# Second expert layer: both token groups returned by accumulating scatter straight into the output

A Trainium2 kernel in raw Bass, reviewed for correctness before it was run.

## The reference

~~~python
import numpy as np
import jax
import jax.numpy as jnp
def _softmax(x, axis=-1):
    return jax.nn.softmax(x, axis=axis)
def _gelu(x):
    return jax.nn.gelu(x, approximate=True)
def _silu(x):
    return jax.nn.silu(x)
def _sigmoid(x):
    return jax.nn.sigmoid(x)
def _layernorm(x, axis=-1, eps=1e-05):
    m = jnp.mean(x, axis=axis, keepdims=True)
    v = jnp.var(x, axis=axis, keepdims=True)
    return (x - m) / jnp.sqrt(v + eps)
def _scatter_add(tgt, idx, src, axis=0):
    return tgt.at[idx].add(src)
def _segment_sum(src, seg, n):
    return jax.ops.segment_sum(src, seg, n)
kernel_name = 'mk_hybrid_d1_jaxref_r8_07c625'
def setup_inputs(seed: int=0):
    np.random.seed(seed)
    _w = jnp.asarray
    def _L0_attn_a_setup():
        import jax, jax.numpy as jnp
        import numpy as np
        B, M, D = (8, 256, 128)
        def _rope_tables(m, d):
            i = jnp.arange(d // 2, dtype=jnp.float32)
            theta = jnp.power(jnp.float32(10000.0), -2.0 * (i - 1.0) / d)
            ang = jnp.arange(m, dtype=jnp.float32)[:, None] * theta[None, :]
            return (jnp.cos(ang), jnp.sin(ang))
        def _rotate(t, cos, sin):
            te, to = (t[..., 0::2], t[..., 1::2])
            re = te * cos + to * sin
            ro = -te * sin + to * cos
            return jnp.stack([re, ro], axis=-1).reshape(t.shape)
        key = jax.random.key(seed)
        kx, kq, kk, kv = jax.random.split(key, 4)
        x = jax.random.normal(kx, (B, M, D), dtype=jnp.float32)
        wq = jax.random.normal(kq, (D, D), dtype=jnp.float32) * 0.02
        wk = jax.random.normal(kk, (D, D), dtype=jnp.float32) * 0.02
        wv = jax.random.normal(kv, (D, D), dtype=jnp.float32) * 0.02
        return {'x': x, 'wq': wq, 'wk': wk, 'wv': wv}
    _L0_attn_a_in = _L0_attn_a_setup()
    def _L0_attn_b_setup():
        import jax, jax.numpy as jnp
        import numpy as np
        import math
        B, T, C = (2, 256, 128)
        H, DK, DV = (16, 64, 64)
        key = jax.random.key(seed)
        ks = jax.random.split(key, 5)
        x = jax.random.normal(ks[0], (B, T, C), dtype=jnp.float32)
        w_q = jax.random.normal(ks[1], (H, DK, C), dtype=jnp.float32) / math.sqrt(C)
        w_k = jax.random.normal(ks[2], (H, DK, C), dtype=jnp.float32) / math.sqrt(C)
        w_v = jax.random.normal(ks[3], (H, DV, C), dtype=jnp.float32) / math.sqrt(C)
        w_o = jax.random.normal(ks[4], (H * DV, C), dtype=jnp.float32) / math.sqrt(C)
        return {'x': x, 'w_q': w_q, 'w_k': w_k, 'w_v': w_v, 'w_o': w_o}
    _L0_attn_b_in = _L0_attn_b_setup()
    def _L0_ffn_setup():
        import jax, jax.numpy as jnp
        import numpy as np
        B, S, D, F, E = (4, 256, 128, 512, 8)
        key = jax.random.key(seed)
        ks = jax.random.split(key, 7)
        s1 = 1.0 / np.sqrt(D)
        s2 = 1.0 / np.sqrt(F)
        x = jax.random.normal(ks[0], (B, S, D), dtype=jnp.float32)
        W1 = jax.random.uniform(ks[1], (E, D, F), jnp.float32, -s1, s1)
        b1 = jax.random.uniform(ks[2], (E, F), jnp.float32, -s1, s1)
        W2 = jax.random.uniform(ks[3], (E, F, D), jnp.float32, -s2, s2)
        b2 = jax.random.uniform(ks[4], (E, D), jnp.float32, -s2, s2)
        Wr = jax.random.uniform(ks[5], (D, E), jnp.float32, -s1, s1)
        br = jax.random.uniform(ks[6], (E,), jnp.float32, -s1, s1)
        return {'x': x, 'W1': W1, 'b1': b1, 'W2': W2, 'b2': b2, 'Wr': Wr, 'br': br}
    _L0_ffn_in = _L0_ffn_setup()
    _d = {'L0_attn_a_x': _L0_attn_a_in['x'], 'L0_attn_a_wq': _L0_attn_a_in['wq'], 'L0_attn_a_wk': _L0_attn_a_in['wk'], 'L0_attn_a_wv': _L0_attn_a_in['wv'], 'L0_attn_b_w_q': _L0_attn_b_in['w_q'], 'L0_attn_b_w_k': _L0_attn_b_in['w_k'], 'L0_attn_b_w_v': _L0_attn_b_in['w_v'], 'L0_attn_b_w_o': _L0_attn_b_in['w_o'], 'L0_ffn_W1': _L0_ffn_in['W1'], 'L0_ffn_b1': _L0_ffn_in['b1'], 'L0_ffn_W2': _L0_ffn_in['W2'], 'L0_ffn_b2': _L0_ffn_in['b2'], 'L0_ffn_Wr': _L0_ffn_in['Wr'], 'L0_ffn_br': _L0_ffn_in['br']}
    _x0 = _d['L0_attn_a_x']
    _d['L0_attn_a_x'] = jax.random.normal(jax.random.fold_in(jax.random.key(seed), 1), (16, 256, 128), dtype=_x0.dtype)
    del _x0
    return _d
def reference(L0_attn_a_x, L0_attn_a_wq, L0_attn_a_wk, L0_attn_a_wv, L0_attn_b_w_q, L0_attn_b_w_k, L0_attn_b_w_v, L0_attn_b_w_o, L0_ffn_W1, L0_ffn_b1, L0_ffn_W2, L0_ffn_b2, L0_ffn_Wr, L0_ffn_br):
    def _L0_attn_a_ref(x, wq, wk, wv):
        import jax, jax.numpy as jnp
        import numpy as np
        B, M, D = (8, 256, 128)
        def _rope_tables(m, d):
            i = jnp.arange(d // 2, dtype=jnp.float32)
            theta = jnp.power(jnp.float32(10000.0), -2.0 * (i - 1.0) / d)
            ang = jnp.arange(m, dtype=jnp.float32)[:, None] * theta[None, :]
            return (jnp.cos(ang), jnp.sin(ang))
        def _rotate(t, cos, sin):
            te, to = (t[..., 0::2], t[..., 1::2])
            re = te * cos + to * sin
            ro = -te * sin + to * cos
            return jnp.stack([re, ro], axis=-1).reshape(t.shape)
        b, m, d = x.shape
        q = x @ wq.T
        k = x @ wk.T
        v = x @ wv.T
        cos, sin = _rope_tables(m, d)
        qr = _rotate(q, cos, sin)
        kr = _rotate(k, cos, sin)
        scale = 1.0 / jnp.sqrt(jnp.float32(d))
        scores = jnp.einsum('bqd,bkd->bqk', qr, kr) * scale
        attn = jax.nn.softmax(scores, axis=-1)
        return jnp.einsum('bqk,bkd->bqd', attn, v)
    def _L0_attn_b_ref(x, w_q, w_k, w_v, w_o):
        import jax, jax.numpy as jnp
        import numpy as np
        import math
        B, T, C = (2, 256, 128)
        H, DK, DV = (16, 64, 64)
        dk = w_q.shape[1]
        q = jnp.einsum('ntc,hdc->nhtd', x, w_q)
        k = jnp.einsum('ntc,hdc->nhtd', x, w_k)
        v = jnp.einsum('ntc,hdc->nhtd', x, w_v)
        a = jnp.einsum('nhtd,nhsd->nhts', q, k) / jnp.sqrt(jnp.asarray(dk, x.dtype))
        t = a.shape[-1]
        mask = jnp.arange(t)[:, None] < jnp.arange(t)[None, :]
        a = jnp.where(mask[None, None], jnp.asarray(-jnp.inf, a.dtype), a)
        a = jax.nn.softmax(a, axis=-1)
        y = jnp.einsum('nhts,nhsd->nthd', a, v)
        y = y.reshape(y.shape[0], y.shape[1], -1)
        return y @ w_o
    def _L0_ffn_ref(x, W1, b1, W2, b2, Wr, br):
        import jax, jax.numpy as jnp
        import numpy as np
        B, S, D, F, E = (4, 256, 128, 512, 8)
        b, s, d = x.shape
        e = Wr.shape[1]
        logits = x @ Wr + br
        idx = jnp.argmax(logits, axis=-1)
        probs = jax.nn.softmax(logits, axis=-1)
        gates = jnp.take_along_axis(probs, idx[..., None], axis=-1)[..., 0]
        xf = x.reshape(-1, d)
        idxf = idx.reshape(-1)
        gf = gates.reshape(-1)
        out = jnp.zeros_like(xf)
        for ei in range(e):
            h = jax.nn.gelu(xf @ W1[ei] + b1[ei], approximate=False)
            y = h @ W2[ei] + b2[ei]
            mask = (idxf == ei).astype(xf.dtype)
            out = out + y * (gf * mask)[:, None]
        return out.reshape(b, s, d)
    x = L0_attn_a_x
    x = x + _L0_attn_a_ref(_layernorm(x, axis=-1), L0_attn_a_wq, L0_attn_a_wk, L0_attn_a_wv)
    x = x + _L0_ffn_ref(_layernorm(x, axis=-1), L0_ffn_W1, L0_ffn_b1, L0_ffn_W2, L0_ffn_b2, L0_ffn_Wr, L0_ffn_br)
    x = x + _L0_attn_b_ref(_layernorm(x, axis=-1), L0_attn_b_w_q, L0_attn_b_w_k, L0_attn_b_w_v, L0_attn_b_w_o)
    x = x + _L0_ffn_ref(_layernorm(x, axis=-1), L0_ffn_W1, L0_ffn_b1, L0_ffn_W2, L0_ffn_b2, L0_ffn_Wr, L0_ffn_br)
    return x
_drawn_inputs = setup_inputs
def setup_inputs(seed=0):
    import zlib
    import numpy as np
    out = dict(_drawn_inputs(seed))
    spreads = {}
    factors = {'L0_attn_a_wq': 8.0, 'L0_attn_a_wk': 8.0, 'L0_ffn_b1': 5.938, 'L0_ffn_b2': 4.257}
    for name, (base, spread) in spreads.items():
        noise = np.random.default_rng([zlib.crc32(name.encode()), seed]).standard_normal(out[name].shape)
        drawn = base * np.exp(spread * noise) if base else spread * noise
        out[name] = jnp.asarray(drawn.astype(out[name].dtype))
    for name, factor in factors.items():
        out[name] = (out[name] * factor).astype(out[name].dtype)
    return out
~~~

## The kernel before

This version passed the check below.

Parts that the change does not touch are left out, as marked.

~~~python
from contextlib import ExitStack
import numpy as np
import concourse.bass as bass
from concourse import mybir
F32 = mybir.dt.float32
F32R = mybir.dt.float32r
BF16 = mybir.dt.bfloat16
I32 = mybir.dt.int32
ALU = mybir.AluOpType
ACT = mybir.ActivationFunctionType
AX = mybir.AxisListType
P = 128
NB, M, D = 16, 256, 128
TPB = M // P
NT = NB * TPB
H, DK = 16, 64
NPAIR = H // 2
E, F = 8, 512
FC = F // P
GROUPS = 2
GBS = (7, 9, 8, 8)
GB0 = tuple(k % GROUPS * GBS[k - k % GROUPS] for k in range(4))
GTS = tuple(n * TPB for n in GBS)
GT0 = tuple(n * TPB for n in GB0)
NJS = tuple(n + E - 1 for n in GTS)
NJ0 = tuple(k % GROUPS * NJS[k - k % GROUPS] for k in range(4))
GT, NJ = max(GTS), max(NJS)
NL = NJS[0] + NJS[1]
DI = D + 2
NONE = NT * P
W1W = F + FC
W2W = FC * D + D
RING = 4
EPS = 1e-5
SCALE_A = float(1.0 / np.sqrt(np.float32(D)))
SCALE_B = float(1.0 / np.sqrt(np.float32(DK)))
MASKED, HIGHEST = -3.0e38, 3.4e38
LENT = NL - 4 - NJS[0]
XCHUNKS = ((0, 4), (4, None))
C_ID, C_UP, C_ONE = 0, P, 2 * P
C_ZERO, C_MASK = 3 * P, 4 * P
C_E8 = 5 * P
C_SCAN = C_E8 + E
C_TILE = C_SCAN + E * sum(GTS)
C_W = C_TILE + NJ * E
def one_pass(ap):
    return ap.bitcast(F32R)
def ds(i, n=1):
    return bass.ds(i, n)
def fixed(v):
    return isinstance(v, int)
def wait(eng, sem, value):
    if not fixed(value) or value > 0:
        eng.wait_ge(sem, value)
def peeled(body, first, last, n=2):
    for s in range(first, last):
        body(s, s % n)
QUADS = NPAIR // 2
S_BANKS, T_BANK, QK_BANK, OUT_BANK, V_BANK = (0, 1, 2, 3), 4, 5, 6, 7
ONCE_BANK = S_BANKS[1]
# ... lines 61 to 71 left out
def build(nc, ids, x, wqk_a, wv_a, rope, w_q, w_k, wv_b, w_o, W1, b1t, W2, b2, Wr, br, cst, out):
    ctx = ExitStack()
    with ctx:
        def sb(name, shape, dt=F32):
            return ctx.enter_context(nc.sbuf_tensor(name, shape, dt))
        def sem(name):
            return ctx.enter_context(nc.semaphore(name))
        xs_dram = [nc.dram_tensor(f"xs_dram{k}", [P * NJS[k], DI], F32, kind="Internal").ap() for k in range(4)]
        yt_dram = [nc.dram_tensor(f"yt_dram{k}", [NONE + P * NJ, D], F32, kind="Internal").ap() for k in range(4)]
        X = sb("X", [P, NT, D])
        idle = sb("idle", [P, 512], BF16)
        CST = sb("CST", [P, C_W])
# ... lines 84 to 88 left out
        WQK = sb("WQK", [P, 4, D])
        WVA = sb("WVA", [P, D])
        ROPE = sb("ROPE", [P, 2, 2 * M])
        WQKh, WQKl = (sb(n, [P, 2, H * DK]) for n in ("WQKh", "WQKl"))
        WVBh, WVBl = (sb(n, [P, H * DK]) for n in ("WVBh", "WVBl"))
        WO = sb("WO", [P, NPAIR, D])
        W1S = sb("W1S", [P, E, W1W])
        W2S = sb("W2S", [P, E, W2W])
        WRS = sb("WRS", [P, E])
        BRS = sb("BRS", [P, E])
        LN = {}
# ... lines 100 to 107 left out
        TOK = sb("TOK", [P, NT, DI])
        XY = sb("XY", [P, NL, DI])
        lent = XY[:, NL - 20:NL, :].rearrange("p j d -> p (j d)")
        xs1 = sb("xs1", [P, 2, D])
        w1b1 = sb("w1b1", [P, 2, W1W])
# ... lines 113 to 127 left out
        WQKB = yT[:, 0].rearrange("p a m -> p (a m)").rearrange("p (a c) -> p a c", a=2)
        WVB = pb.rearrange("p a b -> p (a b)")[:, 0:H * DK]
# ... lines 130 to 133 left out
        LG = sb("LG", [P, NT, E])
        IDS = sb("IDS", [P, NT + NJ], I32)
        POS = sb("POS", [P, NT], I32)
        TE = sb("TE", [P, NL], I32)
# ... lines 138 to 159 left out
        PS = ctx.enter_context(nc.psum_tensor("PS", [P, 8, 512], F32))
        s_cst, s_x0, s_x1, s_x2, s_wa, s_wb, s_wr, s_w1, s_w2, s_xs0 = (
            sem(n) for n in ("cst_in", "x_first_in", "x_second_in", "x_rest_in", "w_attn_a_in", "w_attn_b_in", "w_router_in",
                             "w1_in", "w2_in", "xs_zeroed"))
        s_castb, s_half, s_zero, s_idle = sem("consts_cast"), sem("half_set"), sem("zeros_set"), sem("idle_set")
        (a_xT_ps, a_xT, a_qk_ps, a_qks, a_sin, a_rot, a_rope, a_v_ps, a_v, a_scores, a_max, a_nb, a_exp, a_rinv, a_pT_ps, a_pT,
         a_out_ps, a_x) = (sem("a_" + n) for n in (
             "xT_ps", "xT", "qk_ps", "qks", "sin", "rot", "rope", "v_ps", "v", "scores", "max", "nb", "exp", "rinv", "pT_ps", "pT",
             "out_ps", "x"))
        r_xT_ps, r_xT, r_lg_ps, r_lg = (sem("r_" + n) for n in ("xT_ps", "xT", "lg_ps", "lg"))
        s_nbF = sem("lnF_shift")
        r_step, r_exp, r_pre_ps = (sem("r_" + n) for n in ("step", "exp", "pre_ps"))
        scattered = [sem(f"scattered{k}") for k in range(4)]
        gathered = [sem(f"gathered{k}") for k in range(4)]
        s_base, f_plain = sem("base_stored"), sem("f_plain")
        s_ids = sem("numbers_in")
        xs_in = [[sem(f"xs_in{k}_{c}") for c in range(len(XCHUNKS))] for k in range(4)]
        returned, lent_returned = [sem(f"returned{k}") for k in range(4)], sem("lent_returned")
        f_in, f_xT_ps, f_xT, f_w, f_h_ps, f_gelu, f_y_ps, f_y = (
            sem("f_" + n) for n in ("in", "xT_ps", "xT", "w", "h_ps", "gelu", "y_ps", "y"))
        b_wh, b_wl = (sem(n) for n in ("b_wh", "b_wl"))
        b_comb, b_xT_ps, b_xT, b_xl, b_v_ps, b_v, b_out_ps, b_x = (
            sem("b_" + n) for n in ("comb", "xT_ps", "xT", "xl", "v_ps", "v", "out_ps", "x"))
        b_qk_ps, b_qk, b_s_ps, b_nb, b_exp, b_rinv, b_p, b_pT_ps, b_pT, b_av, b_y = (
            sem("b_h" + n) for n in ("qk_ps", "qk", "s_ps", "nb", "exp", "rinv", "p", "pT_ps", "pT", "av", "y"))
        dve_waited, pool_waited = sem("dve_waited"), sem("pool_waited")
        x_done, s_out = sem("x_done"), sem("out_stored")
        block = ctx.enter_context(nc.Block())
        @block.sync
        def _(sp):
            xv = x.rearrange("b (t p) d -> p (b t) d", p=P)
            ov = out.rearrange("b (t p) d -> p (b t) d", p=P)
            def store(q0, q1):
                for q in range(q0, q1):
                    sp.wait_ge(x_done, q + 1)
                    sp.dma_start(ov[:, 4 * q:4 * q + 4, :], X[:, 4 * q:4 * q + 4, :]).then_inc(s_out, 16)
            sp.dma_start(X[:, 0:4, :], xv[:, 0:4, :]).then_inc(s_x0, 16)
            sp.dma_start(CST[:, :], cst).then_inc(s_cst, 16)
            sp.dma_start(IDS[:, :], ids).then_inc(s_ids, 16)
            sp.dma_start(WQK[:, :, :], wqk_a).then_inc(s_wa, 16)
            sp.dma_start(ROPE[:, :, :], rope).then_inc(s_wa, 16)
            sp.dma_start(X[:, 4:8, :], xv[:, 4:8, :]).then_inc(s_x1, 16)
            sp.dma_start(WVA[:, :], wv_a).then_inc(s_wa, 16)
            sp.dma_start(WRS[:, :], Wr).then_inc(s_wr, 16)
            sp.dma_start(BRS[:, :], br.rearrange("(a e) -> a e", a=1).to_broadcast([P, E])).then_inc(s_wr, 16)
            sp.dma_start(X[:, 8:NT, :], xv[:, 8:NT, :]).then_inc(s_x2, 16)
            sp.wait_ge(s_zero, 4)
            for k in range(4):
                sp.dma_start(xs_dram[k].rearrange("(p j) d -> p j d", p=P), XY[:, 0:NJS[k], :]).then_inc(s_xs0, 16)
            sp.dma_start(W1S[:, :, 0:F], W1.rearrange("e d f -> d e f")).then_inc(s_w1, 16)
            sp.dma_start(W1S[:, :, F:W1W], b1t).then_inc(s_w1, 16)
            for c in range(FC):
                sp.dma_start(W2S[:, :, c * D:(c + 1) * D],
                             W2[:, c * P:(c + 1) * P, :].rearrange("e p d -> p e d")).then_inc(s_w2, 16)
            sp.dma_start(W2S[:, :, FC * D:W2W], b2.rearrange("(a e) d -> a e d", a=1).to_broadcast([P, E, D])
                         ).then_inc(s_w2, 16)
            sp.dma_start(WQKB[:, 0, :], w_q).then_inc(s_wb, 16)
            sp.dma_start(WQKB[:, 1, :], w_k).then_inc(s_wb, 16)
            sp.dma_start(WVB, wv_b).then_inc(s_wb, 16)
            sp.dma_start(WO[:, :, :], w_o.rearrange("(a p) d -> p a d", p=P)).then_inc(s_wb, 16)
            for k in range(4):
                xsv = xs_dram[k].rearrange("(p j) d -> p j d", p=P)
                sp.wait_ge(scattered[k], 16 * GTS[k])
                for c, (j0, j1) in enumerate(XCHUNKS):
                    j1 = NJS[k] if j1 is None else j1
                    sp.dma_start(XY[:, NJ0[k] + j0:NJ0[k] + j1, :], xsv[:, j0:j1, :]).then_inc(xs_in[k][c], 16)
                if k == 3:
                    sp.dma_start(ov[:, GT0[3]:NT, :], X[:, GT0[3]:NT, :]).then_inc(s_base, 16)
                if k % 2 == 1:
                    for kk in (k - 1, k):
                        if kk == 3:
                            break
                        sp.wait_ge(returned[kk], 16 * (NJS[kk] - (LENT if kk == 1 else 0)))
                        if kk == 1:
                            sp.wait_ge(lent_returned, 16 * LENT)
                        t0, gt = GT0[kk], GTS[kk]
                        ytv = yt_dram[kk][t0 * P:(t0 + gt) * P, :].rearrange("(t p) d -> p t d", p=P)
                        sp.dma_start(TOK[:, t0:t0 + gt, 0:D], ytv).then_inc(gathered[kk], 16)
            store(0, GTS[2] // 4)
            sp.wait_ge(returned[3], 16 * NJS[3])
            sp.wait_ge(s_out, GTS[2] // 4 * 16)
        @block.gpsimd
        def _(pool):
            nc.gpsimd.memset(XY[:, 0:NJ, 0:D], 0.0).then_inc(s_zero, 1)
            nc.gpsimd.memset(XY[:, 0:NJ, D + 1], 0.0).then_inc(s_zero, 1)
            pool.wait_ge(s_ids, 16)
            nc.gpsimd.tensor_copy(XY[:, 0:NJ, D].bitcast(I32), IDS[:, NT:NT + NJ]).then_inc(s_zero, 1)
            nc.gpsimd.tensor_copy(TOK[:, :, D].bitcast(I32), IDS[:, 0:NT]).then_inc(s_zero, 1)
            pool.wait_ge(s_half, 1)
            def rstd(ln, n, slot):
                pool.wait_ge(ln["s_var"], n + 1)
                nc.gpsimd.tensor_tensor(ln["rstd"][:, slot, :], ln["var"][:, slot, :], half[:, :],
                                        ALU.pow).then_inc(ln["s_rstd"], 1)
            def scatter(k, t):
                tile = GT0[k] + t
                nc.gpsimd.indirect_dma_start(
                    out=xs_dram[k], out_offset=bass.IndirectOffsetOnAxis(ap=POS[:, tile:tile + 1], axis=0),
                    in_=TOK[:, tile, :], in_offset=None).then_inc(scattered[k], 16)
            def before_scatters(k):
                pool.wait_ge(r_step, STEPS * (k + 1))
                pool.wait_ge(LN["F"]["s_out"], batches(k))
                pool.wait_ge(s_xs0, 64)
            def give_back(k):
                for j in range(NJS[k]):
                    if k == 1 and j == LENT:
                        attn_b(0, 0)
                    tile = NJ0[k] + j
                    pool.wait_ge(f_y, NL * (k // GROUPS) + tile + 1)
                    if k == 3:
                        if j == 0:
                            pool.wait_ge(s_base, 16)
                        nc.gpsimd.indirect_dma_start(
                            out=out.rearrange("b t d -> (b t) d"),
                            out_offset=bass.IndirectOffsetOnAxis(ap=XY[:, tile, D:D + 1].bitcast(I32), axis=0),
                            in_=XY[:, tile, 0:D], in_offset=None, bounds_check=NONE - 1, oob_is_err=False,
                            compute_op=ALU.add).then_inc(returned[3], 16)
                        continue
                    nc.gpsimd.indirect_dma_start(
                        out=yt_dram[k],
                        out_offset=bass.IndirectOffsetOnAxis(ap=XY[:, tile, D:D + 1].bitcast(I32), axis=0),
                        in_=XY[:, tile, 0:D], in_offset=None).then_inc(
                            lent_returned if k == 1 and j < LENT else returned[k], 16)
            def attn_a(s, u):
                if has(s - 4):
                    rstd(LN["F"], s - 4, u)
                if has(s):
                    rstd(LN["A"], s, u)
                b = s - 1
                if has(b):
                    pool.wait_ge(a_qks, b + 1)
                    wait(pool, a_rope, b)
                    if fixed(b) and b == 0:
                        pool.wait_ge(s_wa, 48)
                    nc.gpsimd.tensor_tensor(rot[:, 1, :], qks[:, :], ROPE[:, 1, :], ALU.mult).then_inc(a_sin, 1)
            peeled(attn_a, 0, ROUTE0_AT - 1)
            attn_a(ROUTE0_AT - 1, (ROUTE0_AT - 1) % 2)
            for s in range(ROUTE0_AT, NB + 5):
                attn_a(s, s % 2)
                if s == ROUTE0_AT + 2:
                    before_scatters(0)
                t0 = sum(SCATTERS_A[:s - ROUTE0_AT])
                for t in range(t0, t0 + SCATTERS_A[s - ROUTE0_AT]):
                    scatter(0, t)
            before_scatters(1)
            for t in range(GTS[1]):
                pool.wait_ge(f_in, SCATTER_PACE[0][t])
                scatter(1, t)
            def attn_b(s, u, more=None):
                hb, fb, gb, v = s - 1, s - 2, s - 3, (u + 1) % 2
                for q in range(QUADS):
                    b, t = (hb, q - 1) if q >= 1 else (fb, QUADS - 1)
                    for i in range(4):
                        if has(b):
                            pool.wait_ge(b_rinv, b * H + (4 * t + i + 1))
                            pool.sem_inc(pool_waited)
                            nc.gpsimd.tensor_scalar(pb[:, i, 0:P], pb[:, i, 0:P], rib[:, i, 0:1], 1.0,
                                                    ALU.mult, ALU.mult)
# ... lines 317 to 324 left out
            def scatter2(h):
                if h == 0:
                    before_scatters(2)
                for t in range(GTS[2] * h // H, GTS[2] * (h + 1) // H):
                    scatter(2, t)
            give_back(0)
# ... lines 331 to 334 left out
            before_scatters(3)
            for t in range(GTS[3]):
                pool.wait_ge(f_in, NL + SCATTER_PACE[1][t])
                scatter(3, t)
            give_back(2)
            give_back(3)
        @block.scalar
        def _(act):
# ... lines 343 to 346 left out
            def attn_a(s, u, beside=None):
# ... lines 348 to 369 left out
                if has(b):
                    act.wait_ge(s_nbF, b + 1)
                    for i in range(TPB):
                        last = nc.scalar.activation(TOK[:, TPB * b + i, 0:D], X[:, ds(TPB * b + i), :], ACT.Identity,
                                                    bias=nbF[:, u, i:i + 1], scale=LN["F"]["rstd"][:, u, i:i + 1])
                    last.then_inc(LN["F"]["s_out"], 1)
                b = s - 2
                if has(b):
# ... lines 378 to 390 left out
            def route(k):
                act.wait_ge(r_step, STEPS * k + SHIFT_STEP)
                nc.scalar.activation(r_ex[:, 0:GTS[k], :], r_sh[:, 0:GTS[k], :], ACT.Exp).then_inc(r_exp, 1)
            def load_table(function):
                nc.scalar.activation(unread[:, :], half[:, :], function)
            def experts(layer):
                n0 = NL * layer
                def ring(j):
# ... lines 399 to 419 left out
            def weight_parts(q):
# ... lines 421 to 423 left out
                nc.scalar.copy(one_pass(WQKh[:, q // 2, c]), WQKB[:, q // 2, c]).then_inc(b_wh, 1)
            def attn_b(s, u, q0=0, q1=QUADS):
                hb, fb, gb, v = s - 1, s - 2, s - 3, (u + 1) % 2
                def exp(b, hh):
# ... lines 428 to 490 left out
        def _(dve):
# ... lines 492 to 504 left out
            def norm_var(ln, n, slot):
                dve.wait_ge(ln["s_mv"], n + 1)
                nc.vector.tensor_scalar(ln["var"][:, slot, :], ln["mv"][:, slot, :, 1], EPS, None,
                                        ALU.add).then_inc(ln["s_var"], 1)
            def norm_stats(ln, n, tile, slot):
                bn_stats(ln, n, tile, slot)
                bn_aggr(ln, n, slot)
                norm_var(ln, n, slot)
            def norm_apply(ln, n, tile, slot):
                dve.wait_ge(ln["s_rstd"], n + 1)
                for i in range(TPB):
                    to = TOK[:, tile + i, 0:D] if ln is LN["F"] else ln["out"][:, slot, i, :]
                    last = nc.vector.tensor_scalar(to, X[:, ds(tile + i), :],
                                                   ln["mv"][:, slot, i, 0:1], ln["rstd"][:, slot, i:i + 1],
                                                   ALU.subtract, ALU.mult)
                last.then_inc(ln["s_out"], 1)
            def logits(n, tile, bank):
                dve.wait_ge(r_lg_ps, n + 1)
                nc.vector.tensor_tensor(LG[:, ds(tile, TPB), :],
                                        PS[:, bank, M:M + TPB * E].rearrange("p (t e) -> p t e", t=TPB),
                                        BRS[:, None, :].to_broadcast([P, TPB, E]), ALU.add).then_inc(r_lg, 1)
            def attn_a(s, u, parts=()):
                v = (u + 1) % 2
# ... lines 528 to 562 left out
                if has(f):
                    wait(dve, LN["F"]["s_out"], f - 1)
                    norm_var(LN["F"], f, u)
                part()
# ... lines 567 to 608 left out
                if has(b):
# ... lines 610 to 612 left out
                    nc.vector.tensor_tensor(qk[:, v, :, :].rearrange("p a m -> p (a m)"), rot[:, 0, :], rot[:, 1, :],
                                            ALU.add).then_inc(a_rope, 1)
                part()
            def route(k):
# ... lines 617 to 621 left out
                sh, ex, eq = (r_[:, 0:gt, :] for r_ in (r_sh, r_ex, r_eq))
                hot, inc, exc = (r_[:, 0:E * gt] for r_ in (r_hot, r_inc, r_exc))
                ps, cmp, te = r_ps[:, 0:2 * E * gt], r_cmp[:, 0:nj, :], r_te[:, 0:nj]
                def e_t(ap):
                    return ap.rearrange("p (e t) -> p e t", e=E)
# ... lines 627 to 632 left out
                def over_e(ap):
                    return ap.unsqueeze(2).to_broadcast([P, gt, E])
                dve.wait_ge(r_lg, batches(k))
                yield from then(nc.vector.reduce_max(mx, lg, AX.X))
                yield from then(nc.vector.tensor_tensor(sh, lg, over_e(mx), ALU.subtract))
                yield from then(nc.vector.tensor_tensor(eq, lg, over_e(mx), ALU.is_equal))
                e8 = CST[:, C_E8:C_E8 + E]
                yield from then(nc.vector.tensor_tensor(eq, eq, e8[:, None, :].to_broadcast([P, gt, E]),
                                             ALU.mult))
                yield from then(nc.vector.reduce_max(best, eq, AX.X))
                yield from then(nc.vector.tensor_tensor(e_t(hot).rearrange("p e t -> p t e"),
                                             e8[:, None, :].to_broadcast([P, gt, E]), over_e(best),
                                             ALU.is_equal))
                dve.wait_ge(r_exp, k + 1)
                yield from then(nc.vector.reduce_sum(den, ex, AX.X))
                yield from then(nc.vector.reciprocal(TOK[:, t0:t0 + gt, D + 1], den))
                dve.wait_ge(r_pre_ps, k + 1)
                yield from then(nc.vector.tensor_copy(ps, PS[:, ROUTE_PLACES[k][0], ROUTE_PLACES[k][1]:ROUTE_PLACES[k][1] + 2 * E * gt]))
                assert done[0] == STEPS * k + READ_STEP
                pre = e_t(r_ps[:, 0:E * gt])
                tot = r_ps[:, E * gt:2 * E * gt]
                yield from then(nc.vector.tensor_tensor_scan(inc,
                                                  CST[:, scan0:scan0 + E * gt], tot, 0.0, ALU.mult, ALU.add))
                yield from then(nc.vector.tensor_tensor(exc,
                                             inc, tot, ALU.subtract))
                yield from then(nc.vector.tensor_scalar(r_cnt[:, :], e_t(inc)[:, :, gt - 1], float(P - 1), None, ALU.add))
                yield from then(nc.vector.tensor_scalar(r_cnts[:, :], r_cnt[:, :], 7, None, ALU.logical_shift_right))
                yield from then(nc.vector.tensor_copy(r_nt[:, :], r_cnts[:, :]))
                yield from then(nc.vector.tensor_tensor_scan(r_cum[:, :], CST[:, C_ONE:C_ONE + E], r_nt[:, :], 0.0,
                                                  ALU.mult, ALU.add))
                yield from then(nc.vector.tensor_tensor(r_base[:, :], r_cum[:, :], r_nt[:, :], ALU.subtract))
                yield from then(nc.vector.scalar_tensor_tensor(
                    out=e_t(exc), in0=r_base[:, :].unsqueeze(2).to_broadcast([P, E, gt]), scalar=float(P),
                    in1=e_t(exc), op0=ALU.mult, op1=ALU.add))
                yield from then(nc.vector.tensor_tensor(e_t(exc), pre, e_t(exc), ALU.add))
                yield from then(nc.vector.tensor_tensor(e_t(exc), e_t(exc), e_t(hot), ALU.mult))
                yield from then(nc.vector.reduce_sum(pos, e_t(exc).rearrange("p e t -> p t e"), AX.X))
# ... lines 670 to 672 left out
                yield from then(nc.vector.tensor_scalar(pos, pos, float(nj), None, ALU.mult))
                yield from then(nc.vector.scalar_tensor_tensor(out=POS[:, t0:t0 + gt], in0=tilef,
                                                    scalar=float(1 - nj * P), in1=pos, op0=ALU.mult,
                                                    op1=ALU.add))
                yield from then(nc.vector.tensor_tensor(
                    cmp, CST[:, C_TILE:C_TILE + nj * E].rearrange("p (j e) -> p j e", e=E),
                    r_cum[:, None, :].to_broadcast([P, nj, E]), ALU.is_ge))
                yield from then(nc.vector.reduce_sum(te, cmp, AX.X))
                yield from then(nc.vector.tensor_scalar(TE[:, NJ0[k]:NJ0[k] + nj], te, float(E - 1), None, ALU.min))
                assert done[0] == STEPS * (k + 1), done[0]
            def experts(layer):
                n0 = NL * layer
                def ring(j):
                    return n0 if fixed(j) and j < 2 else n0 + (j - 1)
                parts = route(GROUPS * layer + 1)
                def part():
                    next(parts, None)
                def step(s, u):
                    v, w, r = (u + 1) % 2, u % 2, u % RING
                    part()
                    if has(s - 2, NL):
                        e = dve.value_load(TE[0:1, ds(s - 2)], min_val=0, max_val=E - 1)
                    j = s - 5
                    if has(j, NL):
                        n = n0 + j
                        dve.wait_ge(f_y_ps, n + 1)
                        last_group = layer == 1 and j >= NJS[2]
                        nc.vector.tensor_tensor(XY[:, ds(j), 0:D], PS[:, 6 + v, 0:D],
                                                w2b2[:, (u - 5) % RING, FC * D:W2W], ALU.add).then_inc(
                                                    f_plain if last_group else f_y, 1)
                    part()
                    j = s - 2
                    if has(j, NL):
                        n = n0 + j
                        if fixed(j) and j == 0 and layer == 0:
                            dve.wait_ge(s_w1, 32)
                            dve.wait_ge(s_w2, 16 * (FC + 1))
                        wait(dve, f_h_ps, ring(j))
                        wait(dve, f_gelu, ring(j))
                        nc.vector.tensor_copy(w1b1[:, w, :], W1S[:, ds(e), :])
                    j = s - 5
                    if layer == 1 and NJS[2] <= j < NL:
                        dve.wait_ge(f_plain, j - NJS[2] + 1)
                        nc.vector.tensor_scalar(XY[:, j, 0:D], XY[:, j, 0:D], XY[:, j, D + 1:D + 2], None,
                                                ALU.mult).then_inc(f_y, 1)
                    j = s - 2
                    part()
                    if has(j, NL):
                        wait(dve, f_y, n0 if fixed(j) and j < RING else n0 + (j - (RING - 1)))
                        nc.vector.tensor_copy(w2b2[:, (u - 2) % RING, :], W2S[:, ds(e), :]).then_inc(f_w, 1)
                    if fixed(s) and layer == 1 and 0 <= s - (NL + 1) < min(4, GTS[2] // 4):
                        quarter(s - (NL + 1))
                    part()
                    j = s
                    if has(j, NL):
                        for kk in range(GROUPS):
                            for c, (j0, _) in enumerate(XCHUNKS):
                                if fixed(j) and j == (NJS[GROUPS * layer] if kk else j0):
                                    dve.wait_ge(xs_in[GROUPS * layer + kk][c], 16)
                        wait(dve, f_xT_ps, ring(j))
                        nc.vector.tensor_copy(xs1[:, w, :], XY[:, ds(j), 0:D]).then_inc(f_in, 1)
                for _ in range(AHEAD[layer]):
                    next(parts)
                woven = -((AHEAD[layer] - STEPS) // 4)
                for s in range(woven):
                    step(s, s % RING)
                for _ in parts:
                    pass
                expert_steps(step, woven, first_quarter if layer == 0 else None)
            def first_quarter(i):
                if i == QUADS - 1:
                    dve.wait_ge(b_wh, 5)
                    nc.vector.tensor_tensor(one_pass(WVBl[:, :]), WVB, WVBh[:, :], ALU.subtract).then_inc(b_wl, 1)
                attn_b(0, 0, i, i + 1)
            def weight_parts(q):
                c = slice(q % 2 * 512, q % 2 * 512 + 512)
                dve.wait_ge(b_wh, q + 1)
                nc.vector.tensor_tensor(one_pass(WQKl[:, q // 2, c]), WQKB[:, q // 2, c], WQKh[:, q // 2, c],
                                        ALU.subtract).then_inc(b_wl, 1)
            def combine(tile, s_inc):
                for i in range(TPB):
                    last = nc.vector.scalar_tensor_tensor(
                        out=X[:, ds(tile + i), :], in0=TOK[:, ds(tile + i), 0:D], scalar=TOK[:, tile + i, D + 1:D + 2],
                        in1=X[:, ds(tile + i), :], op0=ALU.mult, op1=ALU.add)
                if s_inc is not None:
                    last.then_inc(s_inc, 1)
            def quarter(q):
                dve.wait_ge(gathered[2], 16)
                for b in range(2):
                    combine(4 * q + TPB * b, x_done if b == 1 else None)
            def attn_b(s, u, q0=0, q1=QUADS, parts=(), so_many=(0, 0, 0, 0)):
                hb, fb, gb, v = s - 1, s - 2, s - 3, (u + 1) % 2
                def maximum(b, hh):
                    dve.wait_ge(b_s_ps, b * NPAIR + (hh // 2 + 1))
                    dve.sem_inc(dve_waited)
                    for c0, c1, m in ((0, P, C_MASK), (P, 3 * P, C_ZERO)):
                        ps = PS[:, S_BANKS[hh % 4], c0:c1]
                        last = nc.vector.tensor_tensor_reduce(
                            ps, ps, CST[:, m:m + c1 - c0], -SCALE_B, HIGHEST, ALU.add, ALU.min,
                            nbb[:, hh % 4, c0 // P:c0 // P + 1])
                    last.then_inc(b_nb, 1)
                def reciprocal(b, hh):
                    cnt = b * H + hh
                    dve.wait_ge(b_exp, cnt + 1)
                    wait(dve, b_p, cnt - 3)
# ... lines 778 to 782 left out
                def part(left):
                    left[0] -= 1
                    if left[0] >= 0:
                        for _ in parts:
                            return
                for q in range(q0, q1):
                    left = [so_many[q]]
                    b, t = (hb, q - 1) if q >= 1 else (fb, QUADS - 1)
# ... lines 791 to 813 left out
                    if q == 2 and has(fb):
                        dve.wait_ge(b_out_ps, fb + 1)
                        if fixed(s) and s == ROUTE2_AT:
                            dve.wait_ge(r_pre_ps, 3)
                        nc.vector.tensor_tensor(X[:, ds(TPB * fb, TPB), :],
                                                PS[:, OUT_BANK, 0:TPB * D].rearrange("p (t d) -> p t d", t=TPB),
                                                X[:, ds(TPB * fb, TPB), :], ALU.add).then_inc(b_x, 1)
                    if has(b):
                        reciprocal(b, 4 * t + 2)
# ... lines 823 to 835 left out
                    if q == 0 and has(s):
                        if s in GB0[0:GROUPS]:
                            dve.wait_ge(gathered[GB0.index(s)], 16)
                        combine(TPB * s, b_comb)
                    if q == 0 and has(gb):
                        norm_apply(LN["F"], gb + NB, TPB * gb, v)
# ... lines 842 to 867 left out
                    weight_parts(3)
                attn_a(s, s % 2, parts if s >= ROUTE0_AT else ())
                if s == ROUTE0_AT + 2:
                    for _ in parts:
                        pass
                if NB + 1 <= s < NB + 4:
                    weight_parts(s - (NB + 1))
            experts(0)
            peeled(attn_b, 1, ROUTE2_AT)
            parts = route(2)
            attn_b(ROUTE2_AT, ROUTE2_AT % 2, parts=parts, so_many=(6, 2, 4, 7))
            attn_b(ROUTE2_AT + 1, (ROUTE2_AT + 1) % 2, parts=parts, so_many=(7, 3, 0, 0))
            attn_b(ROUTE2_AT + 2, ROUTE2_AT % 2)
            peeled(attn_b, ROUTE2_AT + 3, 19)
            experts(1)
            for q in range(min(4, GTS[2] // 4), GTS[2] // 4):
                quarter(q)
        @block.tensor
        def _(pe):
            mm, tr = nc.tensor.matmul, nc.tensor.transpose
            def split(ps, lhs, rhs):
                mm(ps, one_pass(lhs[0]), one_pass(rhs[0]), start=True, stop=False)
                mm(ps, one_pass(lhs[0]), one_pass(rhs[1]), start=False, stop=False)
                return mm(ps, one_pass(lhs[1]), one_pass(rhs[0]), start=False, stop=True)
            def keep_clock(n, bank):
                for _ in range(n):
                    mm(PS[:, bank, :], idle[:, 0:P], idle[:, :], start=True, stop=True)
            def router_T(n, bank):
                pe.wait_ge(LN["F"]["s_out"], n + 1)
                for i in range(TPB):
                    last = tr(PS[:, bank, i * P:(i + 1) * P], TOK[:, TPB * (n % NB) + i, 0:D], ident)
                last.then_inc(r_xT_ps, 1)
# ... lines 900 to 905 left out
            def attn_a(s, u, beside=None):
                v = (u + 1) % 2
                b = s - 1
                if has(b):
                    pe.wait_ge(LN["A"]["s_out"], b + 1)
                    wait(pe, a_xT, b)
                    for i in range(TPB):
# ... lines 913 to 915 left out
                if has(b):
                    if fixed(b) and b == 0:
                        pe.wait_ge(s_wr, 32)
                    wait(pe, r_lg, b)
# ... lines 920 to 930 left out
                if has(b):
                    if fixed(b) and b == 0:
                        pe.wait_ge(s_wa, 48)
                    pe.wait_ge(a_xT, b + 1)
# ... lines 935 to 971 left out
            def route(k):
# ... lines 973 to 978 left out
                mm(PS[:, bank, c0 + n:c0 + 2 * n], onesb[:, :], hot, start=True,
                   stop=True).then_inc(r_pre_ps, 1)
            def experts(layer):
                n0 = NL * layer
                def ring(j):
                    return n0 if fixed(j) and j < 2 else n0 + (j - 1)
                def step(s, u):
# ... lines 986 to 1003 left out
                    if has(j, NL):
                        n = n0 + j
                        pe.wait_ge(f_gelu, n + 1)
                        wait(pe, f_y, ring(j))
                        for c in range(FC):
                            last = mm(PS[:, 6 + w, 0:D], hT[:, w, c, :], w2b2[:, r, c * D:(c + 1) * D],
# ... lines 1010 to 1018 left out
            def first_quarter(i):
                attn_b(0, 0, i, i + 1)
            def attn_b(s, u, q0=0, q1=QUADS):
                hb, fb, gb, v = s - 1, s - 2, s - 3, (u + 1) % 2
                def qk_project(p, x_):
# ... lines 1024 to 1049 left out
                for q in range(q0, q1):
# ... lines 1051 to 1083 left out
                    if has(hb):
                        wait(pe, b_v, hb * QUADS + q)
                        if fixed(s) and s == 1 and q == 0:
                            pe.wait_ge(f_y, NL)
                        for i in range(TPB):
                            last = split(PS[:, V_BANK, i * M:(i + 1) * M], [a[:, i * P:(i + 1) * P] for a in x_],
# ... lines 1090 to 1104 left out
                    if q == 3 and has(s):
                        pe.wait_ge(LN["B"]["s_out"], s + 1)
                        for i in range(TPB):
                            last = tr(PS[:, x_bank(s), i * P:(i + 1) * P], LN["B"]["out"][:, u, i, :], ident)
# ... lines 1109 to 1144 left out
STEPS, SHIFT_STEP, HOT_STEP, READ_STEP = 28, 2, 6, 9
ROUTE2_AT = GBS[2] + 3
ROUTE0_AT = GBS[0] + 5
SCATTERS_A = (0, 0, 2, 2, 2, 3, 3, 2, 0)
ROUTE_PLACES = ((4, M), (5, 0), (6, M), (5, 0))
AHEAD = (8, 0)
SCATTER_PACE = (tuple(2 + 3 * t // 4 for t in range(GTS[1])), tuple(7 + 3 * t // 4 for t in range(GTS[3])))
_OUT = (NB, M, D)
# ... lines 1153 to 1173 left out
def kernel(**inputs):
# ... lines 1175 to 1202 left out
    args = [nc.dram_tensor(n, v.shape, mybir.dt.from_np(v.dtype), kind="ExternalInput").ap()
            for n, v in arrays.items()]
    out = nc.dram_tensor("out_dram", _OUT, F32, kind="ExternalOutput").ap()
# ... lines 1206 to 1209 left out
~~~

## The change

In the second expert layer, group 2 now takes the path that group 3 already used. The residual `X` of the group is stored to `out` as a base, DVE multiplies each expert tile by its gate, and GPSIMD scatters the tiles into `out` with `compute_op=ALU.add`. This drops group 2's trip through `yt_dram[2]`, the gather into `TOK`, the `quarter` combines on DVE and the final stores. Pool waits for each group's base store on `s_base` before its first accumulating scatter.

~~~diff
--- before.py
+++ after.py
@@ -182,18 +182,13 @@
             sem("b_" + n) for n in ("comb", "xT_ps", "xT", "xl", "v_ps", "v", "out_ps", "x"))
         b_qk_ps, b_qk, b_s_ps, b_nb, b_exp, b_rinv, b_p, b_pT_ps, b_pT, b_av, b_y = (
             sem("b_h" + n) for n in ("qk_ps", "qk", "s_ps", "nb", "exp", "rinv", "p", "pT_ps", "pT", "av", "y"))
         dve_waited, pool_waited = sem("dve_waited"), sem("pool_waited")
-        x_done, s_out = sem("x_done"), sem("out_stored")
         block = ctx.enter_context(nc.Block())
         @block.sync
         def _(sp):
             xv = x.rearrange("b (t p) d -> p (b t) d", p=P)
             ov = out.rearrange("b (t p) d -> p (b t) d", p=P)
-            def store(q0, q1):
-                for q in range(q0, q1):
-                    sp.wait_ge(x_done, q + 1)
-                    sp.dma_start(ov[:, 4 * q:4 * q + 4, :], X[:, 4 * q:4 * q + 4, :]).then_inc(s_out, 16)
             sp.dma_start(X[:, 0:4, :], xv[:, 0:4, :]).then_inc(s_x0, 16)
             sp.dma_start(CST[:, :], cst).then_inc(s_cst, 16)
             sp.dma_start(IDS[:, :], ids).then_inc(s_ids, 16)
             sp.dma_start(WQK[:, :, :], wqk_a).then_inc(s_wa, 16)
@@ -222,23 +217,21 @@
                 sp.wait_ge(scattered[k], 16 * GTS[k])
                 for c, (j0, j1) in enumerate(XCHUNKS):
                     j1 = NJS[k] if j1 is None else j1
                     sp.dma_start(XY[:, NJ0[k] + j0:NJ0[k] + j1, :], xsv[:, j0:j1, :]).then_inc(xs_in[k][c], 16)
-                if k == 3:
-                    sp.dma_start(ov[:, GT0[3]:NT, :], X[:, GT0[3]:NT, :]).then_inc(s_base, 16)
-                if k % 2 == 1:
-                    for kk in (k - 1, k):
-                        if kk == 3:
-                            break
+                if k >= GROUPS:
+                    t0, gt = GT0[k], GTS[k]
+                    sp.dma_start(ov[:, t0:t0 + gt, :], X[:, t0:t0 + gt, :]).then_inc(s_base, 16)
+                if k == 1:
+                    for kk in (0, 1):
                         sp.wait_ge(returned[kk], 16 * (NJS[kk] - (LENT if kk == 1 else 0)))
                         if kk == 1:
                             sp.wait_ge(lent_returned, 16 * LENT)
                         t0, gt = GT0[kk], GTS[kk]
                         ytv = yt_dram[kk][t0 * P:(t0 + gt) * P, :].rearrange("(t p) d -> p t d", p=P)
                         sp.dma_start(TOK[:, t0:t0 + gt, 0:D], ytv).then_inc(gathered[kk], 16)
-            store(0, GTS[2] // 4)
+            sp.wait_ge(returned[2], 16 * NJS[2])
             sp.wait_ge(returned[3], 16 * NJS[3])
-            sp.wait_ge(s_out, GTS[2] // 4 * 16)
         @block.gpsimd
         def _(pool):
             nc.gpsimd.memset(XY[:, 0:NJ, 0:D], 0.0).then_inc(s_zero, 1)
             nc.gpsimd.memset(XY[:, 0:NJ, D + 1], 0.0).then_inc(s_zero, 1)
@@ -264,16 +257,16 @@
                     if k == 1 and j == LENT:
                         attn_b(0, 0)
                     tile = NJ0[k] + j
                     pool.wait_ge(f_y, NL * (k // GROUPS) + tile + 1)
-                    if k == 3:
+                    if k >= GROUPS:
                         if j == 0:
-                            pool.wait_ge(s_base, 16)
+                            pool.wait_ge(s_base, 16 * (k - GROUPS + 1))
                         nc.gpsimd.indirect_dma_start(
                             out=out.rearrange("b t d -> (b t) d"),
                             out_offset=bass.IndirectOffsetOnAxis(ap=XY[:, tile, D:D + 1].bitcast(I32), axis=0),
                             in_=XY[:, tile, 0:D], in_offset=None, bounds_check=NONE - 1, oob_is_err=False,
-                            compute_op=ALU.add).then_inc(returned[3], 16)
+                            compute_op=ALU.add).then_inc(returned[k], 16)
                         continue
                     nc.gpsimd.indirect_dma_start(
                         out=yt_dram[k],
                         out_offset=bass.IndirectOffsetOnAxis(ap=XY[:, tile, D:D + 1].bitcast(I32), axis=0),
@@ -695,12 +688,12 @@
                     j = s - 5
                     if has(j, NL):
                         n = n0 + j
                         dve.wait_ge(f_y_ps, n + 1)
-                        last_group = layer == 1 and j >= NJS[2]
+                        last_layer = layer == 1
                         nc.vector.tensor_tensor(XY[:, ds(j), 0:D], PS[:, 6 + v, 0:D],
                                                 w2b2[:, (u - 5) % RING, FC * D:W2W], ALU.add).then_inc(
-                                                    f_plain if last_group else f_y, 1)
+                                                    f_plain if last_layer else f_y, 1)
                     part()
                     j = s - 2
                     if has(j, NL):
                         n = n0 + j
@@ -710,19 +703,17 @@
                         wait(dve, f_h_ps, ring(j))
                         wait(dve, f_gelu, ring(j))
                         nc.vector.tensor_copy(w1b1[:, w, :], W1S[:, ds(e), :])
                     j = s - 5
-                    if layer == 1 and NJS[2] <= j < NL:
-                        dve.wait_ge(f_plain, j - NJS[2] + 1)
+                    if layer == 1 and has(j, NL):
+                        dve.wait_ge(f_plain, j + 1)
                         nc.vector.tensor_scalar(XY[:, j, 0:D], XY[:, j, 0:D], XY[:, j, D + 1:D + 2], None,
                                                 ALU.mult).then_inc(f_y, 1)
                     j = s - 2
                     part()
                     if has(j, NL):
                         wait(dve, f_y, n0 if fixed(j) and j < RING else n0 + (j - (RING - 1)))
                         nc.vector.tensor_copy(w2b2[:, (u - 2) % RING, :], W2S[:, ds(e), :]).then_inc(f_w, 1)
-                    if fixed(s) and layer == 1 and 0 <= s - (NL + 1) < min(4, GTS[2] // 4):
-                        quarter(s - (NL + 1))
                     part()
                     j = s
                     if has(j, NL):
                         for kk in range(GROUPS):
@@ -755,12 +746,8 @@
                         out=X[:, ds(tile + i), :], in0=TOK[:, ds(tile + i), 0:D], scalar=TOK[:, tile + i, D + 1:D + 2],
                         in1=X[:, ds(tile + i), :], op0=ALU.mult, op1=ALU.add)
                 if s_inc is not None:
                     last.then_inc(s_inc, 1)
-            def quarter(q):
-                dve.wait_ge(gathered[2], 16)
-                for b in range(2):
-                    combine(4 * q + TPB * b, x_done if b == 1 else None)
             def attn_b(s, u, q0=0, q1=QUADS, parts=(), so_many=(0, 0, 0, 0)):
                 hb, fb, gb, v = s - 1, s - 2, s - 3, (u + 1) % 2
                 def maximum(b, hh):
                     dve.wait_ge(b_s_ps, b * NPAIR + (hh // 2 + 1))
@@ -879,10 +866,8 @@
             attn_b(ROUTE2_AT + 1, (ROUTE2_AT + 1) % 2, parts=parts, so_many=(7, 3, 0, 0))
             attn_b(ROUTE2_AT + 2, ROUTE2_AT % 2)
             peeled(attn_b, ROUTE2_AT + 3, 19)
             experts(1)
-            for q in range(min(4, GTS[2] // 4), GTS[2] // 4):
-                quarter(q)
         @block.tensor
         def _(pe):
             mm, tr = nc.tensor.matmul, nc.tensor.transpose
             def split(ps, lhs, rhs):
~~~

## The check

The check is the build for the chip, then a run in the instruction-level simulator with its race detector on. The run must end, and the outputs must be finite and agree with the reference within bounds. The ways it can end:

A. it passes
B. a data race: two accesses to the same memory (SBUF, PSUM or DRAM) that nothing orders, a PSUM bank conflict among them
C. a semaphore race: a wait that different increments can meet, or an increment or clear that is not ordered with a wait and can change what the wait sees
D. deadlock or hang: instructions wait on each other for ever, whether the build finds the cycle, the simulator stops, or the run times out
E. NaN or inf turns up in an output or on the way
F. wrong values: finite, but they differ from the reference by more than the check allows
G. a read of memory that was never written or still holds another tile's data, or an access out of bounds
H. the build refuses the kernel: no space, an operand or instruction that the hardware rules do not allow, or a check of the builder such as low-precision accumulation
I. the chip stops the program with an error

## The review, before the run

**Constants.** `GTS` = (14, 18, 16, 16), `NJS` = (21, 25, 23, 23), `NL` = 46, `GT0[2]` = 0 and `GT0[3]` = 16.

**Least trusted: `s_base`.** It used to have one producer, the group 3 base store, and one wait of 16. Now SP issues two stores on it through `.then_inc(s_base, 16)`, for k=2 and k=3, so the total is 32. Pool waits with `pool.wait_ge(s_base, 16 * (k - GROUPS + 1))`, which is 16 in `give_back(2)` and 32 in `give_back(3)`.

The wait of 16 is meant to say that group 2's base has landed. That holds only if no increment of the k=3 store can arrive before it.
- SP issues the k=3 store after `sp.wait_ge(scattered[3], 16 * GTS[3])`.
- Pool issues every `scatter(3, t)` before it calls `give_back(2)`.
- Once those scatters land, SP may issue the second store whether or not Pool has passed its wait of 16.
- Nothing on SP waits for the first base store. Pool's two waits are the only readers of `s_base`.

So the two stores can be in flight together, and 16 can be made of parts of both. The Trainium skill's page "DMA: Bandwidth & Descriptors" says a DMA's 16 increments come from engines that finish independently. It adds that two in-flight DMAs sharing one semaphore can pass a wait before the first has landed, and that one issuing queue does not order completion.

In likely timing the first store lands long before, since group 2's scatters precede the expert phase. That is timing and not an order; an order-based detector sees an increment concurrent with the wait. The consequence would be an accumulating scatter over `out` rows whose base is still being written.

Every other DMA semaphore whose waits are visible is awaited at its full total: `s_wa` 48, `s_w1` 32, `s_xs0` 64, and `scattered[k]` and `returned[k]` in full. The chunks have their own `xs_in[k][c]`. `s_base` is the only one visibly awaited part way.

**Checked and found safe**
- `f_plain`: DVE adds one per layer 1 tile in order, and `dve.wait_ge(f_plain, j + 1)` matches for j = 0..45.
- `f_y`: layer 1 still gives 46 increments, now from the multiply. The `w2b2` wait at step s needs `n0 + s - 5`, which step s-1's multiply has already supplied.
- PE's `wait(pe, f_y, ring(j))` needs tile j-2, multiplied at DVE step j+3, before the add of tile j at step j+5. There is no cycle.
- Pool's pacing for `scatter(3, t)` needs at most `f_in` = `NL + 18`. DVE reaches that before step 23, where it first needs group 3's `xs_in`.
- Gate column: `reciprocal` writes `TOK[..., D + 1]` before `r_step` completes, the scatter copies whole rows, and `XY` loads whole rows, so group 2 has its gate. Padding rows start with gate 0.
- Padding ids go past `NONE - 1` and are dropped by `bounds_check`, as for group 3. Token ids equal tile*128+p, which is the row of `out` viewed as `(b t) d`.
- `X[:, 0:16]` is final when stored: `before_scatters(2)` waits for the group's layernorm output, and `quarter`, the later writer, is gone.
- Group 2's adds (rows of tiles 0–15) are disjoint from group 3's base and adds. The earlier version already ran group 3's adds beside unordered stores to the other half of `out`.
- End of run: `returned[2]` and `returned[3]` each get 23 × 16 and SP waits for both. The removed `x_done` and `s_out` have no remaining visible use.
- Numerics: the same multiply and fp32 add, with the add moved into the DMA. Top-1 routing keeps indices unique.

Chances: A 0.19, B 0.08, C 0.68, D 0.02, E 0.005, F 0.01, G 0.005, H 0.005, I 0.005.

Forecast: C

## The result

The version failed with a semaphore race.

~~~text
SemaphoreRace: SP (I-96) increments semaphore 163:base_stored from 16 to 32 and is not ordered after Pool (I-1732)'s wait for it >= 16, which can be met by SP (I-92) (incremented it to 16) and also by this update: on hardware the wait may pass after either.
~~~

## The repair

A later version passed the same check. Against the failing version:

~~~diff
--- before.py
+++ after.py
@@ -165,19 +165,19 @@
         (a_xT_ps, a_xT, a_qk_ps, a_qks, a_sin, a_rot, a_rope, a_v_ps, a_v, a_scores, a_max, a_nb, a_exp, a_rinv, a_pT_ps, a_pT,
          a_out_ps, a_x) = (sem("a_" + n) for n in (
              "xT_ps", "xT", "qk_ps", "qks", "sin", "rot", "rope", "v_ps", "v", "scores", "max", "nb", "exp", "rinv", "pT_ps", "pT",
              "out_ps", "x"))
         r_xT_ps, r_xT, r_lg_ps, r_lg = (sem("r_" + n) for n in ("xT_ps", "xT", "lg_ps", "lg"))
         s_nbF = sem("lnF_shift")
         r_step, r_exp, r_pre_ps = (sem("r_" + n) for n in ("step", "exp", "pre_ps"))
         scattered = [sem(f"scattered{k}") for k in range(4)]
         gathered = [sem(f"gathered{k}") for k in range(4)]
-        s_base, f_plain = sem("base_stored"), sem("f_plain")
+        s_base, f_plain = [sem(f"base_stored{k}") for k in range(GROUPS)], sem("f_plain")
         s_ids = sem("numbers_in")
         xs_in = [[sem(f"xs_in{k}_{c}") for c in range(len(XCHUNKS))] for k in range(4)]
         returned, lent_returned = [sem(f"returned{k}") for k in range(4)], sem("lent_returned")
         f_in, f_xT_ps, f_xT, f_w, f_h_ps, f_gelu, f_y_ps, f_y = (
             sem("f_" + n) for n in ("in", "xT_ps", "xT", "w", "h_ps", "gelu", "y_ps", "y"))
         b_wh, b_wl = (sem(n) for n in ("b_wh", "b_wl"))
         b_comb, b_xT_ps, b_xT, b_xl, b_v_ps, b_v, b_out_ps, b_x = (
             sem("b_" + n) for n in ("comb", "xT_ps", "xT", "xl", "v_ps", "v", "out_ps", "x"))
         b_qk_ps, b_qk, b_s_ps, b_nb, b_exp, b_rinv, b_p, b_pT_ps, b_pT, b_av, b_y = (
@@ -214,19 +214,19 @@
             sp.dma_start(WO[:, :, :], w_o.rearrange("(a p) d -> p a d", p=P)).then_inc(s_wb, 16)
             for k in range(4):
                 xsv = xs_dram[k].rearrange("(p j) d -> p j d", p=P)
                 sp.wait_ge(scattered[k], 16 * GTS[k])
                 for c, (j0, j1) in enumerate(XCHUNKS):
                     j1 = NJS[k] if j1 is None else j1
                     sp.dma_start(XY[:, NJ0[k] + j0:NJ0[k] + j1, :], xsv[:, j0:j1, :]).then_inc(xs_in[k][c], 16)
                 if k >= GROUPS:
                     t0, gt = GT0[k], GTS[k]
-                    sp.dma_start(ov[:, t0:t0 + gt, :], X[:, t0:t0 + gt, :]).then_inc(s_base, 16)
+                    sp.dma_start(ov[:, t0:t0 + gt, :], X[:, t0:t0 + gt, :]).then_inc(s_base[k - GROUPS], 16)
                 if k == 1:
                     for kk in (0, 1):
                         sp.wait_ge(returned[kk], 16 * (NJS[kk] - (LENT if kk == 1 else 0)))
                         if kk == 1:
                             sp.wait_ge(lent_returned, 16 * LENT)
                         t0, gt = GT0[kk], GTS[kk]
                         ytv = yt_dram[kk][t0 * P:(t0 + gt) * P, :].rearrange("(t p) d -> p t d", p=P)
                         sp.dma_start(TOK[:, t0:t0 + gt, 0:D], ytv).then_inc(gathered[kk], 16)
             sp.wait_ge(returned[2], 16 * NJS[2])
@@ -254,19 +254,19 @@
                 pool.wait_ge(s_xs0, 64)
             def give_back(k):
                 for j in range(NJS[k]):
                     if k == 1 and j == LENT:
                         attn_b(0, 0)
                     tile = NJ0[k] + j
                     pool.wait_ge(f_y, NL * (k // GROUPS) + tile + 1)
                     if k >= GROUPS:
                         if j == 0:
-                            pool.wait_ge(s_base, 16 * (k - GROUPS + 1))
+                            pool.wait_ge(s_base[k - GROUPS], 16)
                         nc.gpsimd.indirect_dma_start(
                             out=out.rearrange("b t d -> (b t) d"),
                             out_offset=bass.IndirectOffsetOnAxis(ap=XY[:, tile, D:D + 1].bitcast(I32), axis=0),
                             in_=XY[:, tile, 0:D], in_offset=None, bounds_check=NONE - 1, oob_is_err=False,
                             compute_op=ALU.add).then_inc(returned[k], 16)
                         continue
                     nc.gpsimd.indirect_dma_start(
                         out=yt_dram[k],
                         out_offset=bass.IndirectOffsetOnAxis(ap=XY[:, tile, D:D + 1].bitcast(I32), axis=0),
~~~

## Why

**The fault.** The change gives `s_base` a second producer and keeps one counter for both. Under `if k >= GROUPS:` SP now runs `sp.dma_start(ov[:, t0:t0 + gt, :], X[:, t0:t0 + gt, :]).then_inc(s_base, 16)` once for k=2 and once for k=3. Pool tells the two apart by value with `pool.wait_ge(s_base, 16 * (k - GROUPS + 1))`: 16 in `give_back(2)`, 32 in `give_back(3)`. Before the change only the k=3 store raised the semaphore, and the single wait asked for its whole total of 16.

**The instructions in the message.** The increment from 16 to 32, SP I-96, is the second of the two, so it is the k=3 store. Counting back over its two `XCHUNKS` loads and the wait on `scattered[3]` reaches I-92, the k=2 store, which the message says made the count 16. Pool I-1732 waits for 16, so it is the wait at `j == 0` of `give_back(2)`.

**The missing order.**
- In Pool's code the loop `scatter(3, t)` comes first, then `give_back(2)` with the wait for 16, then `give_back(3)`.
- On SP, the k=3 store follows `sp.wait_ge(scattered[3], 16 * GTS[3])`. The scatters that meet that wait are all issued before Pool reaches I-1732.
- SP can therefore issue I-96 whether or not Pool has passed I-1732.
- SP never waits for the first store on `s_base`, so I-92 need not have completed when I-96 is issued.

A value of 16 then has two possible sources. The wait was meant to say that the base of group 2 is in `out`, but its value alone does not say so. This is the message's "can be met by SP (I-92) (incremented it to 16) and also by this update".

**The repair.** It changes three places:
- `s_base` becomes `[sem(f"base_stored{k}") for k in range(GROUPS)]`.
- The store increments `s_base[k - GROUPS]`.
- Pool waits with `pool.wait_ge(s_base[k - GROUPS], 16)`.

Each semaphore now has one producer, and its only visible wait asks for that producer's full 16. The k=3 store cannot contribute to group 2's wait, so the later increment needs no order against it. This is a cure and not a way to quiet the check, because the wait now means that this group's base has landed. The repair contains no unrelated line.

The rest of the change stayed as it was in the version that passed: multiplying every layer 1 tile through `f_plain`, the accumulating scatter for both groups with `returned[k]`, the removal of `quarter`, `x_done` and `s_out`, and SP's final waits. None of it caused the failure.

**What is not settled.** The message concerns order. It does not show that the two stores overlapped in the simulated run or that any value in `out` was wrong. Two other repairs seem possible and are not run: waiting for 32 already in `give_back(2)`, or making SP wait until Pool has passed its first wait before issuing the second store. Both could delay work that separate semaphores leave free.

## On a chip

It could do harm on a chip: the Trainium skill's page "DMA: Bandwidth & Descriptors" says that a DMA's 16 increments come from engines that finish independently and that two DMAs in flight on one semaphore can meet a wait before the first has landed. Pool could then start an accumulating scatter into rows of `out` whose base store is still under way, and an addition could be lost. That the two stores would overlap in this kernel's actual timing is not shown.

## The review in hindsight

The review forecast C and named the semaphore, the two stores and the wait that the tool then reported. The deciding step was to ask of the wait for 16 whether "no increment of the k=3 store can arrive before it". It answered this from program order: "Pool issues every `scatter(3, t)` before it calls `give_back(2)`", so SP's wait on `scattered[3]` does not hold the second store behind Pool's wait.

It also saw that the likely timing hides the fault, since group 2's scatters precede the expert phase, and it did not accept timing as an order. Its comparison with the other visible DMA semaphores, each awaited at its full total, isolated the one that was not. The points it listed as safe are consistent with the repaired version, which kept those lines and passed.

## What to carry to other kernels

When a change turns a semaphore's single DMA producer into several, look for any wait below the new total. For each such wait, check whether every later increment is ordered after that wait, or after the DMA the wait stands for has landed; the order in which one queue issues its DMAs does not supply this. Follow the later producer's own gate back to the waiting engine, and if everything it needs is issued before the wait, that wait does not hold it back. Giving each DMA that can be in flight its own semaphore, awaited in full, removed the race here.
